# A change to a kernel

A Trainium2 kernel in raw Bass. Each change is traced through the code before it is run; then its result is given, and at the end why.

## The inputs

From the reference program:

~~~python
kernel_name = 'mk_lm_tower_d1_tok_ids256_r4_29c906'
~~~

The reference program's inputs, by name, type and shape:

~~~text
x: int32 [8, 512]
L0_tok_token_emb: float32 [8000, 64]
L0_tok_instr_emb: float32 [1024, 64]
L0_tok_arg_emb: float32 [1024, 64]
L0_tok_gamma: float32 [64]
L0_tok_beta: float32 [64]
L0_attn_Wcq: float32 [64, 96]
L0_attn_q_norm_w: float32 [96]
L0_attn_Wq_nope: float32 [96, 512]
L0_attn_Wq_rope: float32 [96, 1024]
L0_attn_Wckv: float32 [64, 32]
L0_attn_kv_norm_w: float32 [32]
L0_attn_Wk_nope: float32 [32, 512]
L0_attn_Wv: float32 [32, 512]
L0_attn_Wk_rope: float32 [64, 64]
L0_attn_W_imp: float32 [64, 1]
L0_attn_Wsel_k: float32 [64, 1536]
L0_attn_Wsel_v: float32 [64, 512]
L0_attn_Wwin_k: float32 [64, 1536]
L0_attn_Wwin_v: float32 [64, 512]
L0_attn_Wgate: float32 [64, 3]
L0_attn_Wproj: float32 [512, 64]
L0_ffn_router_w: float32 [8, 64]
L0_ffn_w1: float32 [8, 64, 64]
L0_ffn_b1: float32 [8, 64]
L0_ffn_w2: float32 [8, 64, 64]
L0_ffn_b2: float32 [8, 64]
~~~

## The kernel

This version passes the check below. Parts that the changes do not touch are left out, as marked.

~~~python
import concourse.bass as bass
from concourse import mybir
from contextlib import ExitStack
B, T, C = 8, 512, 64
P = 128
NT = T // P
TILES = B * NT
NH, NOPE, ROPE, VD = 16, 32, 64, 32
HD = NOPE + ROPE
CQ, CKV = 96, 32
KEEP = 128
QW = NOPE + ROPE + NOPE
LAT = CQ + CKV + ROPE
# ... lines 14 to 18 left out
PSCALE = 2.0 ** 15
K_ID, K_MASK, K_COS, K_SIN, K_IOTA, K_DESC, K_STK, K_END = 0, 128, 384, 704, 1024, 1152, 1164, 1228
# ... lines 21 to 25 left out
def tower(nc, d, out):
    fp32, bf16, fp16, i32 = mybir.dt.float32, mybir.dt.bfloat16, mybir.dt.float16, mybir.dt.int32
    ALU, ACT, AX = mybir.AluOpType, mybir.ActivationFunctionType, mybir.AxisListType
    ds = bass.ds
    ctx = ExitStack()
    with ctx:
        def sb(name, shape, dt=fp32):
            return ctx.enter_context(nc.sbuf_tensor(name, shape, dt))
# ... lines 34 to 38 left out
        ident = cst[:, K_ID:K_ID + P]
        cos5 = cst[:, K_COS:K_COS + 5 * ROPE].rearrange("p (t r) -> p t r", t=5)
        sin5 = cst[:, K_SIN:K_SIN + 5 * ROPE].rearrange("p (t r) -> p t r", t=5)
# ... lines 42 to 80 left out
        xn_all = sb("xn_all", [P, TILES * C])
        xnT_all = sb("xnT_all", [P, B * T])
# ... lines 83 to 95 left out
        vall = sb("vall", [P, 9, NH * VD])
# ... lines 97 to 109 left out
        xn_b = sb("xn_b", [P, NT, C])
        xnT_b = sb("xnT_b", [P, T])
# ... lines 112 to 115 left out
        k1T = sb("k1T", [P, 2, T], fp16)
# ... lines 117 to 119 left out
        qs = [sb(f"qs{i}", [P, NT, QW]) for i in range(2)]
        kk = [sb(f"kk{i}", [P, 5, P]) for i in range(2)]
        work = big[:].rearrange("p a n -> p (a n)")
        NPR, NRT, NOB = 7 * P, 2 * 5 * ROPE, NT * 3 * VD
        pr = [work[:, i * NPR:(i + 1) * NPR] for i in range(2)]
        pT = [work[:, (2 + i) * NPR:(3 + i) * NPR].bitcast(fp16).rearrange("p (c n) -> p c n", c=2) for i in range(2)]
        rt = [work[:, 4 * NPR + i * NRT:4 * NPR + (i + 1) * NRT].rearrange("p (a t r) -> p a t r", a=2, t=5)
# ... lines 127 to 136 stand in the diff
        qkinv = sb("qkinv", [P, 3])
        kfix = sb("kfix", [P, 1])
        unscale = sb("unscale", [P, 1])
# ... lines 140 to 149 left out
        S = [ps(f"S{i}", [P, 1024]) for i in range(2)]
        PT = ps("PT", [P, 1024])
        O = ps("O", [P, 512])
        X = ps("X", [P, 512])
        s = {n: sem(n) for n in [
            "ld_x", "ld_cst", "ld_w", "ld_wimp", "gathered0", "gathered1", "gathered2", "kconst",
            "dve_chain", "pool_chain", "act_chain", "pe_chain",
# ... lines 157 to 168 stand in the diff
            "ffn_h", "ffn_gelu", "ffn_cb", "ffn_hs", "ffn_y", "ffn_yT", "ffn_back", "ffn_out1", "ffn_out", "stored"]}
# ... lines 170 to 176 left out
                self.eng.wait_ge(self.sem, self.n)
# ... lines 178 to 187 stand in the diff
            return b * NX + len(LEAD)
# ... lines 189 to 191 left out
        def _(sp):
# ... lines 193 to 211 left out
            for dst, name in ((wkw_raw, "L0_attn_Wwin_k"), (wks_raw, "L0_attn_Wsel_k")):
                src = d[name].rearrange("c (h r) -> c h r", h=NH)
# ... lines 214 to 236 left out
            def load_ranks(b):
                sp.dma_start(rank_b[:], rankT[:, ds(b, 1), :].rearrange("p a t -> p (a t)")).then_inc(s["ld_rank"], 16)
            def load_rows(b):
                sp.dma_start(xnT_b[0:C], xnT_all[0:C, ds(b * T, T)]).then_inc(s["ld_xnT"], 16)
            load_latents(0)
# ... lines 242 to 259 stand in the diff
                sp.dma_start(out_v[ds(b, 1)].rearrange("a p t c -> (a p) t c"),
                             h_all[:, ds(b * NT * C, NT * C)].rearrange("p (t c) -> p t c", t=NT)).then_inc(s["stored"], 16)
            sp.wait_ge(s["stored"], 16 * B)
        @block.gpsimd
        def _(g):
            ch = Chain(g, "pool_chain")
            g.memset(ones[:], 1.0).then_inc(s["kconst"], 1)
# ... lines 267 to 273 stand in the diff
                g.memset(vh[i][:, 1, :, VD:VD + 1], 0.0).then_inc(s["ones_col"], 1)
            g.sem_inc(s["osum_done"], 2)
            g.memset(b2[:], 0.0).then_inc(s["kconst"], 1)
            g.memset(pairsel_in[:], 0.0).then_inc(s["kconst"], 1)
            g.sem_inc(s["xn_row"], 1)
            g.sem_inc(s["xn_kept"], 16)
            g.sem_inc(s["t2_up"], 32)
            g.wait_ge(s["idx_ready"], 1)
            tables = [d["L0_tok_token_emb"], d["L0_tok_instr_emb"], d["L0_tok_arg_emb"]]
            for b in range(B):
                for t in range(NT):
                    for a in range(3):
# ... lines 286 to 289 left out
                        ).then_inc(s[f"gathered{[b_lo <= b < b_hi for b_lo, b_hi in PARTS].index(True)}"], 16)
# ... lines 291 to 297 stand in the diff
                    g.tensor_tensor(krc[i], kr[:, half * hb + i], cos5[:, 0:NT, :], ALU.mult)
                    last = g.tensor_tensor(krs[i], kr[:, half * hb + i], sin5[:, 0:NT, :], ALU.mult)
# ... lines 300 to 305 left out
            g.wait_ge(s["lat_rsqrt"], 1)
# ... lines 307 to 357 stand in the diff
                g.nop(nofuse=True)
                h3 = h_all[:, ds(i * (NT * C), NT * C)].rearrange("p (t c) -> p t c", t=NT)
                g.tensor_scalar(lnr[:], lnmv[:, :, 1], 1e-5, None, ALU.add).then_inc(s["ln_pool"], 1)
# ... lines 361 to 364 left out
                g.tensor_tensor(x3, x3, lnr[:].unsqueeze(2).to_broadcast([P, NT, C]), ALU.mult).then_inc(s["xn_row"], 1)
# ... lines 366 to 383 left out
                last.then_inc(s["comb_ready"], 1)
# ... lines 385 to 409 stand in the diff
            ch.link(g.tensor_tensor(b2_rest[:], b2[:], b2_parts[:, 0, 0:C], ALU.subtract))
            ch.link(g.tensor_copy(b2_parts[:, 1, 0:C], b2_rest[:]))
            g.tensor_tensor(b2_parts[:, 2, 0:C], b2_rest[:], b2_parts[:, 1, 0:C], ALU.subtract)
            g.memset(lat_f[:, 1024:1024 + 3 * T], 0.0)
# ... lines 414 to 420 stand in the diff
            normalise(B - 1, xn_all[:, (B - 1) * NT * C:].rearrange("p (t c) -> p t c", t=NT))
            weight_parts(B - 1, B, 2)
        @block.scalar
        def _(act):
            def copy(dst, src):
                return nc.scalar.activation(dst, src, ACT.Copy)
            act.sem_inc(s["x_evac"], 1)
            act.sem_inc(s["probs_ready"], 2)
            k = 0
            for b_lo, b_hi in PARTS:
# ... lines 431 to 438 left out
                for b in range(b_lo, b_hi):
                    for k2 in range(2):
                        act.wait_ge(s["lat_psum"], 2 * b + k2 + 1)
                        src = [S[1], PT][b % 2][:, 512 * k2:512 * k2 + 2 * (LAT + 3)].rearrange("p (t c) -> p t c", t=2)
# ... lines 443 to 454 left out
            nc.scalar.activation(gate_all[:], gate_all[:], ACT.Exp).then_inc(s["gexp_out"], 1)
# ... lines 456 to 467 stand in the diff
                act.wait_ge(s["max_ready"], U + 1)
                act.wait_ge(s["pT_psum"], U + 1)
                for k, (lo, n) in enumerate(((0, n1), (4 * P, n2), (5 * P, n3))):
# ... lines 471 to 485 stand in the diff
                    if rows is not None and t == 2:
                        i = 2 if lo == 0 else 3
                        last = copy(xnT_b[0:C, i * P:(i + 1) * P], PT[0:C, 3 * P:4 * P] if lo == 0 else ZT[0:C])
# ... lines 489 to 509 stand in the diff
                        value(b + 1, (t - 2) * 2)
                    if last < 2 or t < 1:
                        probs(u + 3, (t + 3) % NT, b, U + t + 3)
                    if last == 1 and nxt is None and t == 1:
                        route_exp(0, B - 1, 1)
# ... lines 515 to 518 left out
            def value(b, i):
                act.wait_ge(s["v_psum"], b * 9 + i + 1)
                if i < 4:
# ... lines 522 to 532 stand in the diff
                    evac(k1n[:], X[:, 0:T], x)
# ... lines 534 to 553 stand in the diff
                if not first:
                    attended(2)
# ... lines 556 to 574 stand in the diff
                last_heads(b, nxt)
# ... lines 576 to 613 left out
        def _(dve):
# ... lines 615 to 667 left out
            v.tensor_copy(wrow[:, 8:9], wrow[:, 3:4]).then_inc(s["wrow_ready"], 1)
# ... lines 669 to 679 stand in the diff
            for raw, buf in ((wvw_raw, wvwh), (wvs_raw, wvsh)):
# ... lines 681 to 683 left out
            v.scalar_tensor_tensor(wvh[0:CKV, 1], wv[0:CKV], vscale[0:CKV, 1:2], wvh[0:CKV, 0], ALU.mult, ALU.subtract).then_inc(s["wv_scaled"], 1)
# ... lines 685 to 688 left out
                v.tensor_copy(buf[C:P, 1], buf[0:C, 1]).then_inc(s["wv_scaled"], 1)
# ... lines 690 to 699 left out
                v.tensor_copy(buf[C:P, 1], buf[0:C, 1]).then_inc(s["wqk_split"], 1)
# ... lines 701 to 723 left out
            for i, (b_lo, b_hi) in enumerate(PARTS):
                n0, n1 = b_lo * NT, b_hi * NT
# ... lines 726 to 754 left out
                v.scalar_tensor_tensor(cqT[0:CQ, 1, :], X[0:CQ, 0:T], 1.0, cqT[0:CQ, 0, :], ALU.mult, ALU.subtract).then_inc(s["x_low"], 1)
            def split_rows(b):
                dve.wait_ge(s["ld_xnT"], b * 16 + 16)
                v.tensor_copy(xh[0:C], xnT_b[0:C]).then_inc(s["x_rows"], 1)
                dve.wait_ge(s["x_rows"], b * 2 + 1)
                v.tensor_tensor(xh[C:P], xnT_b[0:C], xh[0:C], ALU.subtract).then_inc(s["x_rows"], 1)
            def split_selected(b, x):
                dve.wait_ge(s["x_evac"], x + 2)
                v.tensor_copy(selh[0:C], selxT[0:C]).then_inc(s["x_sel"], 1)
                dve.wait_ge(s["x_sel"], b * 2 + 1)
                v.tensor_tensor(selh[C:P], selxT[0:C], selh[0:C], ALU.subtract).then_inc(s["x_sel"], 1)
# ... lines 766 to 786 left out
            v.tensor_copy(rankT[:], S[0][:, 0:NT * B].rearrange("p (t b) -> p b t", t=NT)).then_inc(s["phaseA"], 1)
# ... lines 788 to 799 stand in the diff
                par = u % 2
                n1, n2, n3 = kblocks(t)
# ... lines 802 to 818 left out
            def value(b, i):
                dve.wait_ge(s["v_psum"], b * 9 + i + 1)
                if i < 4:
                    v.tensor_scalar(vall[:, i, :], VBANK[i % 4], qkinv[:, 2:3], None, ALU.mult).then_inc(s["v_dve"], 1)
                else:
                    v.tensor_copy(vall[:, i, :], VBANK[i % 4]).then_inc(s["v_dve"], 1)
# ... lines 825 to 834 left out
            def choose(b_lo, b_hi, step, k):
                n0, n1 = b_lo * NT, b_hi * NT
# ... lines 837 to 870 left out
            def split_keys(b, x):
# ... lines 872 to 874 left out
                v.scalar_tensor_tensor(k1T[:, 1, :], k1n[:], qkscale[:, 2:3], k1T[:, 0, :], ALU.mult, ALU.subtract).then_inc(s["k1_moved"], 1)
            def turn(b, H, p, last, nxt=None, rows=None):
# ... lines 877 to 890 stand in the diff
                    if last < 2 or t < 3:
                        take_lo(u + 1, (t + 1) % NT, U + t + 1)
                    if rows is not None and t == 1:
                        row_stats(rows)
                    if nxt is None and last == 1:
                        choose(0, B - 1, t, 1)
                    if nxt is None and last == 2 and t < 2:
                        choose(0, B - 1, t + 4, 1)
                    if nxt is not None and last == 2 and t >= 2:
                        if t == 2:
                            dve.wait_ge(s["v_split"], H + 1)
                        value(b + 1, (t - 2) * 2 + 1)
                combine(p, b, H)
# ... lines 904 to 982 left out
# ... lines 983 to 988 stand in the diff
            for a, src in enumerate((xf, instr, argsf)):
# ... lines 990 to 1040 left out
            def x_wait(x):
                pe.wait_ge(s["x_evac"], x + 1)
            def q_proj(h, x):
                x_wait(x)
                pe.nop(nofuse=True)
                for t in range(NT):
                    for c, a in ((0, 0), (0, 1), (1, 0)):
                        last = mm(X[:, t * QW:(t + 1) * QW], cqT[:, c, t * P:(t + 1) * P],
                                  wqh[:, a].rearrange("c h q -> c (h q)")[:, ds(h * QW, QW)], start=(c + a == 0), stop=(c == 1))
                last.then_inc(s["x_ready"], 1)
            def k_proj(h, x):
# ... lines 1052 to 1057 left out
                for a in range(2):
# ... lines 1059 to 1080 stand in the diff
                    x_wait(x)
                    pe.wait_ge(s["ld_lat"], b * 32 + 32)
                    for t in range(NT):
                        last = tp(X[0:CQ, t * P:(t + 1) * P], lat_b[:, t, 0:CQ], ident)
# ... lines 1085 to 1091 stand in the diff
                elif kind == "sel":
                    x_wait(x)
                    pe.wait_ge(s["onehot_ready"], b + 1)
                    for t in range(NT):
# ... lines 1096 to 1101 stand in the diff
                    pe.wait_ge(s["x_rows"], b * 2 + 2)
                    pe.wait_ge(s["x_sel"], b * 2 + 2)
                    k_proj(int(kind[2]), x)
            def scores(u, t, par, U):
# ... lines 1106 to 1119 stand in the diff
                src = pr[u % 2]
                if rows is not None and t == 1:
                    pe.wait_ge(s["xn_row"], rows + 2)
                    pe.nop(nofuse=True)
                    turn_rows(0, 2)
                    turn_rows(1, 3)
                if rows is not None and t in (0, 2):
                    pe.nop(nofuse=True)
                if rows is not None and t == 2:
                    turn_rows(2, 3)
                    turn_rows(3, 7)
                if rows is not None and t == 0:
# ... lines 1132 to 1139 stand in the diff
            def values(u, t, p, U, first):
                pe.wait_ge(s["pT_sb"], U + 2)
# ... lines 1142 to 1153 left out
                last.then_inc(s["pv_done"], 1)
            def turn(h, H, xb, p, last, b=None, nxt=None, rows=None):
# ... lines 1156 to 1180 stand in the diff
                        value(b, (t - 2) * 2)
                        value(b, (t - 2) * 2 + 1)
                    values(u, t, p, U + t, H)
            def value(b, i):
                if i >= 4 and i % 2 == 0:
                    pe.wait_ge(s["v_act"], b * 5 + (i - 4) // 2 + 1)
                if i >= 4 and i % 2 == 1:
                    pe.wait_ge(s["v_dve"], b * 4 + (i - 5) // 2 + 1)
                if i == 0:
                    pe.wait_ge(s["k1_moved"], b * 2 + 2)
                if i < 4:
                    for c, a in ((0, 0), (0, 1), (1, 0)):
                        last = mm(VBANK[i % 4], k1T[:, c, i * P:(i + 1) * P], wvh[:, a], start=(c + a == 0), stop=(c == 1))
                elif i < 8:
                    for a in range(2):
                        last = mm(VBANK[i % 4], xh[:, (i - 4) * P:(i - 3) * P], wvwh[:, a], start=(a == 0), stop=(a == 1))
                else:
                    for a in range(2):
                        last = mm(VBANK[i % 4], selh[:], wvsh[:, a], start=(a == 0), stop=(a == 1))
                last.then_inc(s["v_psum"], 1)
            def behind(b, nxt, H, first):
                def attended(c):
                    if c >= 2:
                        pe.wait_ge(s[["oT_act", "oT_dve"][c % 2]], (b - 1) * 2 + 1)
# ... lines 1205 to 1219 stand in the diff
                    attended(0)
# ... lines 1221 to 1228 stand in the diff
                    attended(3)
# ... lines 1230 to 1241 left out
                last.then_inc(s["attn_psum"], 1)
# ... lines 1243 to 1249 stand in the diff
                    pe.wait_ge(s["t2_up"], 32 * (b + 2))
                for c in chunks:
# ... lines 1252 to 1254 left out
                    half = slice((c % 2) * C, (c % 2) * C + C)
                    mm(S[c // 2][:, (c % 2) * 512:(c % 2) * 512 + 512], w1[half, c // 2].rearrange("i e o -> i (e o)"),
                       xnT_all[half, b * T:(b + 1) * T], start=True, stop=True).then_inc(s["ffn_h"], 1)
# ... lines 1258 to 1270 stand in the diff
# ... lines 1271 to 1273 left out
            with pe.Fori(0, B - 1) as b:
# ... lines 1275 to 1286 stand in the diff
            def turn_weights(k, rows):
# ... lines 1288 to 1419 left out
~~~

## The check

Each version is built for the chip and then run in the instruction-level simulator with its race detector on. The run must end, and the outputs must be finite and agree with the reference within bounds. A version can fail by a data race, a semaphore race, a deadlock, NaN or inf, wrong values, a read of memory that it has not written, or a refusal by the build. The simulator fills memory that was never written with NaN and refuses most reads of bytes that still belong to an earlier tile.

## Change 1, to the kernel above

~~~diff
--- before.py
+++ after.py
@@ -127,10 +127,10 @@
               for i in range(2)]
         obr = [work[:, 4 * NPR + 2 * NRT + i * NOB:4 * NPR + 2 * NRT + (i + 1) * NOB].rearrange("p (t k d) -> p t k d", t=NT, k=3)
                for i in range(2)]
-        qT = [sb(f"qT{i}", [P, T]) for i in range(2)]
+        qparts = sb("qparts", [P, 2, NT, QW], fp16)
+        kparts = sb("kparts", [P, 2, 5, P], fp16)
         qh = [sb(f"qh{i}", [P, 2, T], fp16) for i in range(2)]
-        kwT = [sb(f"kwT{i}", [P, T]) for i in range(2)]
-        ksT = [sb(f"ksT{i}", [P, KEEP]) for i in range(2)]
+        kh = [sb(f"kh{i}", [P, 2, 5 * P], fp16) for i in range(2)]
         vh = [sb(f"vh{i}", [P, 2, 9, VD + 1], fp16) for i in range(2)]
         wrow = sb("wrow", [P, 11])
         vscale = sb("vscale", [P, 2])
@@ -157,12 +157,12 @@
             "pos_ready", "posT", "idx_ready", "emb_summed", "var_ready", "std_ready", "xn_ready",
             "xnT_psum", "xnT_sb", "lat_psum", "lat_sb", "lat_rsqrt", "lat_done", "imp_sb", "imp_psum", "rank_ready", "rank_psum", "rank_sb",
             "gsum_psum", "gexp_in", "gexp_out", "wq_scaled", "wT_psum", "wT_sb", "wabs_psum", "wabs_sb",
-            "phaseA", "zero_rows", "wrow_ready", "wbound_psum", "wv_scaled", "wqk_split", "q_high", "q_split", "x_low", "x_rows", "x_sel", "ones_col",
+            "phaseA", "zero_rows", "wrow_ready", "wbound_psum", "wv_scaled", "wqk_split", "q_high", "q_split", "k_high", "k_split", "q_turned", "k_turned", "x_low", "x_rows", "x_sel", "ones_col",
             "ld_lat", "ld_rank", "ld_xnT", "onehot_ready", "k1_moved",
             "v_psum", "v_act", "v_dve", "v_high", "v_split",
             "scores_ready", "max_ready", "probs_ready", "pT_psum", "pT_hi", "pT_sb", "pv_done", "comb_done",
             "coef_chain", "osum_part", "osum_done",
-            "x_ready", "x_evac", "rope_tmp", "rope_q", "rope_k",
+            "x_ready", "x_evac", "rope_tq", "rope_tk", "rope_q", "rope_k",
             "oT_psum", "oT_act", "oT_dve", "attn_psum", "h_done",
             "ld_ffn", "ln_chain", "ln_stats", "ln_pool", "xn_row", "t2_psum", "t2_sb", "t2_up", "xn_kept", "rl_psum", "rl_sb",
             "rexp_in", "rexp_out", "comb", "part_chain", "comb_ready", "pairsel_ready", "cT_psum", "cT_sb",
@@ -178,10 +178,10 @@
         VBANK = [S[0][:, 0:512], S[0][:, 512:1024], S[1][:, 0:512], S[1][:, 512:1024]]
         ZT = PT[:, 7 * P:8 * P]
         TBANK = [X[0:C, :], S[0][0:C, 0:512]]
-        LEAD = ["cq", "k1", "qp0", "qp1", "sel", "kp0", "kp1", "qT0", "kT0", "sT0", "qT1"]
-        NX = (NH - 2) * 4 + 1 + len(LEAD)
+        LEAD = ["cq", "qp0", "sel", "k1", "kp0", "qp1", "kp1"]
+        NX = (NH - 2) * 2 + len(LEAD)
         def x_index(p, kind):
-            return 4 * p + ["kT", "qp", "kp", "qT"].index(kind)
+            return 2 * p + ["kp", "qp"].index(kind)
         def x_lead(kind):
             return LEAD.index(kind) - len(LEAD)
         def xbase(b):
@@ -242,18 +242,45 @@
             load_rows(0)
             sp.wait_ge(s["phaseA"], 1)
             load_ranks(0)
+            def turn_keys(par, H):
+                sp.wait_ge(s["k_split"], H + 1)
+                sp.nop(nofuse=True)
+                sp.wait_ge(s["scores_ready"], H * NT + NT)
+                sp.nop(nofuse=True)
+                sp.dma_start_transpose(out=kh[par][:].rearrange("p a (t n) -> p (a t) n", n=P),
+                                       in_=kparts[:].rearrange("p a t n -> p (a t n)")).then_inc(s["k_turned"], 16)
+            def turn_queries(par, H):
+                sp.wait_ge(s["q_split"], H + 1)
+                sp.nop(nofuse=True)
+                sp.wait_ge(s["scores_ready"], H * NT + NT)
+                sp.nop(nofuse=True)
+                sp.dma_start_transpose(out=qh[par][:].rearrange("p a (t n) -> p (a t) n", n=P),
+                                       in_=qparts[:].rearrange("p a t n -> p (a t n)")).then_inc(s["q_turned"], 16)
+            def turn_first(b):
+                turn_queries(0, b * NH)
+                turn_keys(0, b * NH)
+                turn_queries(1, b * NH + 1)
+                turn_keys(1, b * NH + 1)
             with sp.Fori(0, B - 1) as b:
-                sp.wait_ge(s["x_ready"], xbase(b) + x_lead("sel") + 1)
+                turn_first(b)
                 load_latents(b + 1)
                 load_ranks(b + 1)
-                sp.wait_ge(s["x_ready"], xbase(b) + x_index(NH - 3, "kp") + 1)
                 load_rows(b + 1)
-            for b in range(B - 1):
-                sp.wait_ge(s["xn_row"], b + 2)
-                sp.dma_start(xn_all[:, b * NT * C:(b + 1) * NT * C].rearrange("p (t c) -> p t c", t=NT), xn_b[:]).then_inc(s["xn_kept"], 16)
-                sp.wait_ge(s["rl_psum"], b + 1)
+                with sp.Fori(0, NH // 2 - 1) as hp:
+                    for par in range(2):
+                        turn_keys(par, b * NH + hp * 2 + (par + 2))
+                        turn_queries(par, b * NH + hp * 2 + (par + 2))
+            turn_first(B - 1)
+            for hp in range(NH // 2 - 1):
+                turn_keys(0, (B - 1) * NH + hp * 2 + 2)
+                turn_queries(0, (B - 1) * NH + hp * 2 + 2)
+                sp.wait_ge(s["xn_row"], hp + 2)
+                sp.dma_start(xn_all[:, hp * NT * C:(hp + 1) * NT * C].rearrange("p (t c) -> p t c", t=NT), xn_b[:]).then_inc(s["xn_kept"], 16)
+                turn_keys(1, (B - 1) * NH + hp * 2 + 3)
+                turn_queries(1, (B - 1) * NH + hp * 2 + 3)
+                sp.wait_ge(s["rl_psum"], hp + 1)
                 for half in range(2):
-                    sp.dma_start(xnT_all[half * C:half * C + C, b * T:(b + 1) * T], xnT_b[0:C]).then_inc(s["t2_up"], 16)
+                    sp.dma_start(xnT_all[half * C:half * C + C, hp * T:(hp + 1) * T], xnT_b[0:C]).then_inc(s["t2_up"], 16)
             out_v = out.rearrange("b (t p) c -> b p t c", p=P)
             with sp.Fori(0, B) as b:
                 sp.wait_ge(s["ffn_out"], b + 1)
@@ -267,7 +294,9 @@
             g.memset(wknBD[:], 0.0).then_inc(s["kconst"], 1)
             g.memset(wimp[:], 0.0).then_inc(s["kconst"], 1)
             for i in range(2):
-                g.memset(kk[i][:, :, 0:NOPE], 0.0).then_inc(s["kconst"], 1)
+                g.memset(kparts[:, i, :, 0:NOPE], 0.0).then_inc(s["kconst"], 1)
+            g.sem_inc(s["q_turned"], 16)
+            g.sem_inc(s["k_turned"], 16)
             g.memset(lat_all[:, :, LAT:LATP], 0.0).then_inc(s["kconst"], 1)
             for i in range(2):
                 g.memset(vh[i][:, 0, :, VD:VD + 1], 1.0).then_inc(s["ones_col"], 1)
@@ -291,7 +320,8 @@
             kr = lat_all[:, :, CQ + CKV:LAT].rearrange("p (b t) r -> p b t r", b=B)
             hf, hb = ROPE // 2, B // 2
             krc, krs = ([buf[i // 2].rearrange("p (b t r) -> p b t r", b=2, t=NT)[:, i % 2] for i in range(hb)]
-                        for buf in ([q[:].rearrange("p t q -> p (t q)") for q in qs], [q[:] for q in qT]))
+                        for buf in ([q[:].rearrange("p t q -> p (t q)") for q in qs],
+                                    [q[:].rearrange("p a n -> p (a n)").bitcast(fp32) for q in qh]))
             for half in range(2):
                 g.wait_ge(s["lat_sb"], B * (half + 1))
                 for i in range(hb):
@@ -307,51 +337,61 @@
             for lo, hi, f in ((0, CQ, st[:, 2, 0:TILES]), (CQ, P, st[:, 2, TILES:])):
                 g.tensor_tensor(lat_all[:, :, lo:hi], lat_all[:, :, lo:hi],
                                 f.unsqueeze(2).to_broadcast([P, TILES, hi - lo]), ALU.mult).then_inc(s["lat_done"], 1)
-            def rope(src, tmp, done, tiles, base_tmp):
+            def rope(src, tmp, part, done, tiles, n):
                 v = src[:, 0:tiles, NOPE:HD]
                 g.tensor_tensor(tmp[:, 0, 0:tiles, :], v, cos5[:, 0:tiles, :], ALU.mult)
-                g.tensor_tensor(tmp[:, 1, 0:tiles, :], v, sin5[:, 0:tiles, :], ALU.mult).then_inc(s["rope_tmp"], 1)
-                g.wait_ge(s["rope_tmp"], base_tmp)
+                g.tensor_tensor(tmp[:, 1, 0:tiles, :], v, sin5[:, 0:tiles, :], ALU.mult).then_inc(part, 1)
+                g.wait_ge(part, n)
                 hf = ROPE // 2
                 g.tensor_tensor(src[:, 0:tiles, NOPE:NOPE + hf], tmp[:, 0, 0:tiles, 0:hf], tmp[:, 1, 0:tiles, hf:ROPE], ALU.subtract)
                 g.tensor_tensor(src[:, 0:tiles, NOPE + hf:HD], tmp[:, 0, 0:tiles, hf:ROPE], tmp[:, 1, 0:tiles, 0:hf], ALU.add).then_inc(done, 1)
             def rope_q(par, b, hh, x):
                 g.wait_ge(s["x_evac"], x + 2)
-                rope(qs[par], rt[0], s["rope_q"], NT, b * (2 * NH) + hh * 2 + 1)
+                rope(qs[par], rt[0], s["rope_tq"], s["rope_q"], NT, b * NH + hh + 1)
             def rope_k(par, b, hh, x):
                 g.wait_ge(s["x_evac"], x + 2)
-                rope(kk[par], rt[1], s["rope_k"], 5, b * (2 * NH) + hh * 2 + 2)
-            def split_query(par, b, hh, x):
-                g.wait_ge(s["x_evac"], x + 2)
+                rope(kk[par], rt[1], s["rope_tk"], s["rope_k"], 5, b * NH + hh + 1)
+            def split_query(par, b, hh):
+                H = b * NH + hh
+                g.wait_ge(s["rope_q"], H + 1)
                 g.nop(nofuse=True)
-                g.tensor_copy(qh[par][:, 0, :], qT[par][:]).then_inc(s["q_high"], 1)
-                g.wait_ge(s["q_high"], b * NH + hh + 1)
+                g.wait_ge(s["q_turned"], H * 16 + 16)
                 g.nop(nofuse=True)
-                g.tensor_tensor(qh[par][:, 1, :], qT[par][:], qh[par][:, 0, :], ALU.subtract).then_inc(s["q_split"], 1)
+                g.tensor_copy(qparts[:, 0], qs[par][:]).then_inc(s["q_high"], 1)
+                g.wait_ge(s["q_high"], H + 1)
+                g.nop(nofuse=True)
+                g.tensor_tensor(qparts[:, 1], qs[par][:], qparts[:, 0], ALU.subtract).then_inc(s["q_split"], 1)
+            def split_key(par, b, hh):
+                H = b * NH + hh
+                g.wait_ge(s["rope_k"], H + 1)
+                g.nop(nofuse=True)
+                g.wait_ge(s["k_turned"], H * 16 + 16)
+                g.nop(nofuse=True)
+                g.tensor_copy(kparts[:, 0, :, NOPE:P], kk[par][:, :, NOPE:P]).then_inc(s["k_high"], 1)
+                g.wait_ge(s["k_high"], H + 1)
+                g.nop(nofuse=True)
+                g.tensor_tensor(kparts[:, 1, :, NOPE:P], kk[par][:, :, NOPE:P], kparts[:, 0, :, NOPE:P], ALU.subtract).then_inc(s["k_split"], 1)
+            def query(par, b, hh, x):
+                rope_q(par, b, hh, x)
+                split_query(par, b, hh)
+            def key(par, b, hh, x):
+                rope_k(par, b, hh, x)
+                split_key(par, b, hh)
             def branch_sum(par, b, hh):
                 g.wait_ge(s["comb_done"], b * NH + hh + 2)
                 g.wait_ge(s["osum_done"], b * NH + hh + 2)
                 g.tensor_tensor(osum[:], obr[par][:, :, 0, :], obr[par][:, :, 1, :], ALU.add).then_inc(s["osum_part"], 1)
                 g.wait_ge(s["osum_part"], b * NH + hh + 1)
                 g.tensor_tensor(o_b[:, :, ds(hh * VD, VD)], osum[:], obr[par][:, :, 2, :], ALU.add).then_inc(s["osum_done"], 1)
-            def split_values(par, b, hh):
-                V = vall[:, :, ds(hh * VD, VD)]
-                g.tensor_copy(vh[par][:, 0, :, 0:VD], V).then_inc(s["v_high"], 1)
+            def low_values(par, b, hh):
                 g.wait_ge(s["v_high"], b * NH + hh + 1)
                 g.nop(nofuse=True)
-                g.tensor_tensor(vh[par][:, 1, :, 0:VD], V, vh[par][:, 0, :, 0:VD], ALU.subtract).then_inc(s["v_split"], 1)
-            def split_first(b):
-                g.wait_ge(s["v_act"], b * 5 + 5)
-                g.wait_ge(s["v_dve"], b * 4 + 4)
-                g.nop(nofuse=True)
-                split_values(0, b, 0)
-            rope_q(0, 0, 0, xbase(0) + x_lead("qp0"))
-            rope_k(0, 0, 0, xbase(0) + x_lead("kp0"))
-            rope_q(1, 0, 1, xbase(0) + x_lead("qp1"))
-            rope_k(1, 0, 1, xbase(0) + x_lead("kp1"))
-            split_query(0, 0, 0, xbase(0) + x_lead("qT0"))
-            split_first(0)
-            split_query(1, 0, 1, xbase(0) + x_lead("qT1"))
+                g.tensor_tensor(vh[par][:, 1, :, 0:VD], vall[:, :, ds(hh * VD, VD)], vh[par][:, 0, :, 0:VD], ALU.subtract).then_inc(s["v_split"], 1)
+            query(0, 0, 0, xbase(0) + x_lead("qp0"))
+            key(0, 0, 0, xbase(0) + x_lead("kp0"))
+            query(1, 0, 1, xbase(0) + x_lead("qp1"))
+            low_values(0, 0, 0)
+            key(1, 0, 1, xbase(0) + x_lead("kp1"))
             def normalise(i, x3):
                 g.wait_ge(s["ln_stats"], i + 1)
                 g.wait_ge(s["xn_kept"], i * 16 + 16)
@@ -385,25 +425,22 @@
             def heads(b, rows=False):
                 with g.Fori(0, NH // 2 - 1) as hp:
                     for par in range(2):
-                        split_values(1 - par, b, hp * 2 + (par + 1))
-                        rope_q(par, b, hp * 2 + (par + 2), xbase(b) + hp * 8 + x_index(par, "qp"))
-                        rope_k(par, b, hp * 2 + (par + 2), xbase(b) + hp * 8 + x_index(par, "kp"))
+                        key(par, b, hp * 2 + (par + 2), xbase(b) + hp * 4 + x_index(par, "kp"))
+                        query(par, b, hp * 2 + (par + 2), xbase(b) + hp * 4 + x_index(par, "qp"))
                         if rows and par == 0:
                             normalise(hp, xn_b[:])
-                        split_query(par, b, hp * 2 + (par + 2), xbase(b) + hp * 8 + x_index(par, "qT"))
+                        low_values(1 - par, b, hp * 2 + (par + 1))
                         branch_sum(par, b, hp * 2 + par)
             with g.Fori(0, B - 1) as b:
                 heads(b)
-                split_values(1, b, NH - 1)
+                query(0, b + 1, 0, xbase(b + 1) + x_lead("qp0"))
+                low_values(1, b, NH - 1)
                 branch_sum(0, b, NH - 2)
-                rope_q(0, b + 1, 0, xbase(b + 1) + x_lead("qp0"))
-                rope_k(0, b + 1, 0, xbase(b + 1) + x_lead("kp0"))
-                rope_q(1, b + 1, 1, xbase(b + 1) + x_lead("qp1"))
+                key(0, b + 1, 0, xbase(b + 1) + x_lead("kp0"))
+                query(1, b + 1, 1, xbase(b + 1) + x_lead("qp1"))
                 branch_sum(1, b, NH - 1)
-                rope_k(1, b + 1, 1, xbase(b + 1) + x_lead("kp1"))
-                split_query(0, b + 1, 0, xbase(b + 1) + x_lead("qT0"))
-                split_first(b + 1)
-                split_query(1, b + 1, 1, xbase(b + 1) + x_lead("qT1"))
+                low_values(0, b + 1, 0)
+                key(1, b + 1, 1, xbase(b + 1) + x_lead("kp1"))
             g.wait_ge(s["ld_ffn"], 16 * 24)
             ch.link(g.memset(b2_parts[:], 0.0))
             ch.link(g.tensor_copy(b2_parts[:, 0, 0:C], b2[:]))
@@ -414,7 +451,7 @@
             ch.link(g.tensor_copy(pairsel[:], pairsel_in[:]))
             g.sem_inc(s["pairsel_ready"], 1)
             heads(B - 1, True)
-            split_values(1, B - 1, NH - 1)
+            low_values(1, B - 1, NH - 1)
             branch_sum(0, B - 1, NH - 2)
             branch_sum(1, B - 1, NH - 1)
             weight_parts(0, B - 1, 1)
@@ -456,12 +493,18 @@
             def evac(dst, src, x):
                 act.wait_ge(s["x_ready"], x + 1)
                 copy(dst, src).then_inc(s["x_evac"], 1)
-            def evac_q(par, x):
+            def evac_q(par, x, H=None):
+                if H is not None:
+                    act.wait_ge(s["q_split"], H)
                 evac(qs[par][:], X[:, 0:512].rearrange("p (t q) -> p t q", t=NT), x)
-            def evac_k(par, x):
-                act.wait_ge(s["x_ready"], x + 1)
-                nc.scalar.activation(kk[par][:, :, NOPE:P], X[:, 0:5 * HD].rearrange("p (t q) -> p t q", t=5), ACT.Copy,
-                                     scale=kfix[:]).then_inc(s["x_evac"], 1)
+            def evac_k(par, x, H=None):
+                if H is not None:
+                    act.wait_ge(s["k_split"], H)
+                evac(kk[par][:, :, NOPE:P], X[:, 0:5 * HD].rearrange("p (t q) -> p t q", t=5), x)
+            def high_values(par, b, hh):
+                act.wait_ge(s["v_dve"], b * 4 + 4)
+                act.wait_ge(s["pv_done"], (b * NH + hh) * NT - 2)
+                copy(vh[par][:, 0, :, 0:VD], vall[:, :, ds(hh * VD, VD)]).then_inc(s["v_high"], 1)
             def probs(u, t, b, U):
                 n1, n2, n3 = kblocks(t)
                 par = u % 2
@@ -471,15 +514,13 @@
                     last = nc.scalar.activation(pr[par][:, lo:lo + n], S[par][:, lo:lo + n], ACT.Exp,
                                                 bias=negm[par][:, k:k + 1], scale=-1.0)
                 last.then_inc(s["probs_ready"], 1)
-            def take_hi(u, t, U, keys=None, rows=None):
+            def take_hi(u, t, U, rows=None):
                 par = u % 2
                 n1, n2, n3 = kblocks(t)
                 act.wait_ge(s["pT_psum"], U + 3)
                 act.wait_ge(s["pv_done"], U + 1)
                 for lo, n in ((0, n1), (4 * P, P + n3)):
                     last = nc.scalar.activation(pT[par][:, 0, lo:lo + n], PT[:, lo:lo + n], ACT.Copy, scale=PSCALE)
-                    if lo > 0 and keys is not None:
-                        last = copy(keys, ZT)
                     if rows is not None and t == 1 and lo == 0:
                         act.wait_ge(s["t2_up"], rows * 32 + 32)
                         last = copy(xnT_b[0:C, 0:2 * P], PT[0:C, 2 * P:4 * P])
@@ -489,21 +530,20 @@
                     if rows is not None and t == 0 and lo == 0:
                         last = copy(logits[:, ds(rows * (NT * NE), NT * NE)], PT[:, P:P + NT * NE])
                     last.then_inc(s["pT_hi"], 1)
-            def turn(b, U, xb, p, last, nxt=None, rows=None):
+            def turn(b, h, xb, p, last, nxt=None, rows=None):
+                H = b * NH + h
+                U = H * NT
                 for t in range(NT):
                     u = p * NT + t
-                    if t == 0 and last < 2:
-                        evac(kwT[1 - p][:], X[:, 0:T], xb + x_index(0, "kT"))
-                    if t == 1 and last < 1:
-                        evac_q(p, xb + x_index(0, "qp"))
-                    if t == 2 and last < 1:
-                        evac_k(p, xb + x_index(0, "kp"))
-                    if t == 3 and last < 1:
-                        evac(qT[p][:], X[:, 0:T], xb + x_index(0, "qT"))
-                    if nxt is not None and last in (1, 2):
-                        lead(LEAD[:7], (t - 1 if last == 1 else t + 3), nxt)
+                    if t == 0 and last < 1:
+                        evac_k(p, xb + x_index(0, "kp"), H + 1)
+                        evac_q(p, xb + x_index(0, "qp"), H + 1)
+                    if t == 2 and last < 2:
+                        high_values(1 - p, b, h + 1)
+                    if nxt is not None:
+                        lead(t if last == 1 else t + 4, nxt, b * NH + NH)
                     if last < 2 or t < 3:
-                        take_hi(u + 1, (t + 1) % NT, U + t + 1, ksT[1 - p][:] if t == 0 and last < 2 else None, rows)
+                        take_hi(u + 1, (t + 1) % NT, U + t + 1, rows)
                     if nxt is not None and last == 2 and t >= 2:
                         if t == 2:
                             act.wait_ge(s["v_split"], b * NH + NH)
@@ -522,11 +562,10 @@
                     nc.scalar.activation(vall[:, i, :], VBANK[i % 4], ACT.Copy, scale=qkinv[:, 2:3]).then_inc(s["v_act"], 1)
                 else:
                     copy(vall[:, i, :], VBANK[i % 4]).then_inc(s["v_act"], 1)
-            def lead(kinds, i, nxt):
-                if not 0 <= i < len(kinds):
+            def lead(i, nxt, H=None):
+                if i >= len(LEAD):
                     return
-                kind = kinds[i]
-                x = nxt + LEAD.index(kind)
+                kind, x = LEAD[i], nxt + i
                 if kind == "cq":
                     evac(cqT[0:CQ, 0, :], X[0:CQ, 0:T], x)
                 elif kind == "k1":
@@ -534,20 +573,18 @@
                 elif kind == "sel":
                     evac(selxT[0:C], X[0:C, 0:KEEP], x)
                 elif kind[:2] == "qp":
-                    evac_q(int(kind[2]), x)
+                    evac_q(int(kind[2]), x, H)
                 elif kind[:2] == "kp":
-                    evac_k(int(kind[2]), x)
+                    evac_k(int(kind[2]), x, H)
             def behind(b, nxt, U, first):
                 def attended(c):
                     act.wait_ge(s["oT_psum"], (b - 1) * 4 + c + 1)
                     copy(oT[:, c, :], PT[:, 0:512]).then_inc(s["oT_act"], 1)
-                evac(qT[0][:], X[:, 0:T], nxt + LEAD.index("qT0"))
                 value(b, 4)
-                evac(kwT[0][:], X[:, 0:T], nxt + LEAD.index("kT0"))
                 value(b, 6)
-                evac(ksT[0][:], X[:, 0:KEEP], nxt + LEAD.index("sT0"))
                 value(b, 8)
-                evac(qT[1][:], X[:, 0:T], nxt + LEAD.index("qT1"))
+                act.wait_ge(s["v_dve"], b * 4 + 4)
+                copy(vh[0][:, 0, :, 0:VD], vall[:, :, 0:VD]).then_inc(s["v_high"], 1)
                 if not first:
                     attended(0)
                 probs(0, 0, b, U)
@@ -556,19 +593,18 @@
                 probs(1, 1, b, U + 1)
                 take_hi(0, 0, U)
                 probs(2, 2, b, U + 2)
-            for i in range(7):
-                lead(LEAD, i, 0)
+            for i in range(len(LEAD)):
+                lead(i, 0)
             value(0, 0)
             value(0, 2)
             behind(0, 0, 0, True)
             def heads(b, rows=False):
                 with act.Fori(0, NH // 2 - 1) as hp:
                     for p in range(2):
-                        turn(b, b * (NH * NT) + hp * 8 + p * NT, xbase(b) + hp * 8 + p * 4, p, 0,
-                             rows=hp if rows and p == 1 else None)
+                        turn(b, hp * 2 + p, xbase(b) + hp * 4 + p * 2, p, 0, rows=hp if rows and p == 1 else None)
             def last_heads(b, nxt):
                 for p in range(2):
-                    turn(b, b * (NH * NT) + (NH - 2 + p) * NT, xbase(b) + (NH - 2 + p) * 4, p, 1 + p, nxt)
+                    turn(b, NH - 2 + p, None, p, 1 + p, nxt)
             with act.Fori(0, B - 1) as b:
                 heads(b)
                 nxt = xbase(b + 1) - len(LEAD)
@@ -669,11 +705,12 @@
             dve.wait_ge(s["wbound_psum"], 1)
             v.tensor_scalar(vscale[:, 0:1], PT[:, 0:1], 8.0 / PSCALE, 1e-30, ALU.mult, ALU.max)
             v.tensor_scalar(qkinv[:, 0:1], PT[:, 1:2], 20.0 / PSCALE, 1e-6, ALU.mult, ALU.max)
-            v.tensor_scalar(qkinv[:, 1:2], PT[:, 2:3], 10.0 / PSCALE, 1e-30, ALU.mult, ALU.max)
+            v.tensor_scalar(qkinv[:, 1:2], PT[:, 2:3], 10.0 / PSCALE, 1e-6, ALU.mult, ALU.max)
             L(v.tensor_scalar(qkinv[:, 2:3], PT[:, 3:4], 16.0 / PSCALE, 6.0 / PSCALE, ALU.mult, ALU.add))
             v.tensor_tensor(kfix[:], qkinv[:, 0:1], qkinv[:, 1:2], ALU.mult)
             L(v.tensor_tensor(unscale[:], qkinv[:, 0:1], qkinv[:, 2:3], ALU.mult))
             v.tensor_scalar(unscale[:], unscale[:], -1.0, None, ALU.mult)
+            v.tensor_scalar(kfix[:], kfix[:], -1.0, None, ALU.mult)
             v.reciprocal(vscale[:, 1:2], vscale[:, 0:1])
             L(v.reciprocal(qkscale[:], qkinv[:]))
             v.tensor_scalar(wvh[0:CKV, 0], wv[0:CKV], vscale[0:CKV, 1:2], None, ALU.mult)
@@ -788,12 +825,12 @@
             def maxima(u, t, U):
                 par = u % 2
                 n1, n2, n3 = kblocks(t)
-                dve.wait_ge(s["scores_ready"], U + 1)
+                dve.wait_ge(s["scores_ready"], U + 9)
                 dve.nop(nofuse=True)
                 for k, (lo, n, m) in enumerate(((0, n1, mask_c[:, T - n1:T]), (4 * P, n2, mask_c[:, 0:n2]),
                                                 (5 * P, n3, mask_w[:, 2 * P - n3:2 * P]))):
                     z = S[par][:, lo:lo + n]
-                    last = v.tensor_tensor_reduce(out=z, in0=z, in1=m, scale=unscale[:] if k == 0 else -1.0, scalar=3.0e38, op0=ALU.add, op1=ALU.min,
+                    last = v.tensor_tensor_reduce(out=z, in0=z, in1=m, scale=unscale[:] if k == 0 else kfix[:], scalar=3.0e38, op0=ALU.add, op1=ALU.min,
                                                   accum_out=negm[par][:, k:k + 1])
                 last.then_inc(s["max_ready"], 1)
             def take_lo(u, t, U):
@@ -877,14 +914,13 @@
                 U = H * NT
                 for t in range(NT):
                     u = p * NT + t
-                    if nxt is not None and last == 1 and t == 1:
+                    if nxt is not None and last == 1 and t == 0:
                         low_cq(nxt + LEAD.index("cq"))
                     if nxt is not None and last == 2 and t == 1:
-                        dve.wait_ge(s["scores_ready"], U + NT)
+                        dve.wait_ge(s["scores_ready"], U + NT + 8)
                         split_keys(b + 1, nxt + LEAD.index("k1"))
                     if nxt is not None and last == 1 and t == 3:
                         split_rows(b + 1)
-                    if nxt is not None and last == 2 and t == 2:
                         split_selected(b + 1, nxt + LEAD.index("sel"))
                     if last < 2 or t < 1:
                         maxima(u + 3, (t + 3) % NT, U + t + 3)
@@ -983,6 +1019,7 @@
         def _(pe):
             mm, tp = nc.tensor.matmul, nc.tensor.transpose
             pe.sem_inc(s["pv_done"], 2)
+            pe.sem_inc(s["scores_ready"], 8)
             pe.sem_inc(s["pT_psum"], 2)
             pe.wait_ge(s["ld_cst"], 16)
             pe.wait_ge(s["pos_ready"], 1)
@@ -1059,22 +1096,6 @@
                     last = mm(X[:, NT * HD:5 * HD], selh[:], wks[:, a].rearrange("c h q -> c (h q)")[:, ds(h * HD, HD)],
                               start=(a == 0), stop=(a == 1))
                 last.then_inc(s["x_ready"], 1)
-            def q_turn(par, x, H):
-                x_wait(x)
-                pe.wait_ge(s["rope_q"], H + 1)
-                for t in range(NT):
-                    last = tp(X[:, t * P:(t + 1) * P], qs[par][:, t, :], ident)
-                last.then_inc(s["x_ready"], 1)
-            def k_turn(par, x, H):
-                x_wait(x)
-                pe.wait_ge(s["rope_k"], H + 1)
-                for t in range(NT):
-                    last = tp(X[:, t * P:(t + 1) * P], kk[par][:, t, :], ident)
-                last.then_inc(s["x_ready"], 1)
-            def s_turn(par, x, H):
-                x_wait(x)
-                pe.wait_ge(s["rope_k"], H + 1)
-                tp(X[:, 0:P], kk[par][:, 4, :], ident).then_inc(s["x_ready"], 1)
             def lead(kind, b, nxt):
                 x = nxt + LEAD.index(kind)
                 if kind == "cq":
@@ -1085,7 +1106,6 @@
                     last.then_inc(s["x_ready"], 1)
                 elif kind == "k1":
                     x_wait(x)
-                    pe.wait_ge(s["x_low"], b + 1)
                     for t in range(NT):
                         last = tp(X[:, t * P:(t + 1) * P], lat_b[:, t, CQ:LATP], ident)
                     last.then_inc(s["x_ready"], 1)
@@ -1096,6 +1116,7 @@
                         last = mm(X[0:C, 0:KEEP], xn_b[:, t, :], onehot[:, t, :], start=(t == 0), stop=(t == NT - 1))
                     last.then_inc(s["x_ready"], 1)
                 elif kind[:2] == "qp":
+                    pe.wait_ge(s["x_low"], b + 1)
                     q_proj(int(kind[2]), x)
                 elif kind[:2] == "kp":
                     pe.wait_ge(s["ld_xnT"], b * 16 + 16)
@@ -1106,14 +1127,14 @@
                 pe.wait_ge(s["probs_ready"], U + 1)
                 z = S[u % 2]
                 n1, n2, n3 = kblocks(t)
-                q = qT[par][:, t * P:(t + 1) * P]
-                for c, a in ((0, 0), (0, 1), (1, 0)):
-                    mm(z[:, 0:n1], qh[par][:, c, t * P:(t + 1) * P], k1T[:, a, 0:n1], start=(c + a == 0), stop=(c == 1))
-                mm(z[:, 4 * P:5 * P], q, ksT[par][:], start=True, stop=True)
-                mm(z[:, 5 * P:5 * P + n3], q, kwT[par][:, (t + 1) * P - n3:(t + 1) * P], start=True, stop=True).then_inc(s["scores_ready"], 1)
+                for lo, n, keys in ((0, n1, k1T[:, :, 0:n1]), (4 * P, n2, kh[par][:, :, NT * P:5 * P]),
+                                    (5 * P, n3, kh[par][:, :, (t + 1) * P - n3:(t + 1) * P])):
+                    for c, a in ((0, 0), (0, 1), (1, 0)):
+                        last = mm(z[:, lo:lo + n], qh[par][:, c, t * P:(t + 1) * P], keys[:, a, :], start=(c + a == 0), stop=(c == 1))
+                last.then_inc(s["scores_ready"], 1)
             def turn_rows(i, block):
                 return tp(PT[0:C, block * P:(block + 1) * P], xn_b[:, i, :], ident)
-            def turn_probs(u, t, U, keys=None, rows=None):
+            def turn_probs(u, t, U, rows=None):
                 pe.wait_ge(s["probs_ready"], U + 3)
                 pe.wait_ge(s["pT_sb"], U + 1)
                 n1, n2, n3 = kblocks(t)
@@ -1132,8 +1153,6 @@
                     for i in range(NT):
                         last = mm(PT[:, P + i * NE:P + (i + 1) * NE], xnT_b[:, i * P:(i + 1) * P], rwT[:], start=True, stop=True)
                     last.then_inc(s["rl_psum"], 1)
-                if keys is not None:
-                    tp(ZT, kk[keys][:, 4, :], ident)
                 for lo in list(range(0, n1, P)) + list(range(4 * P, 5 * P + n3, P)):
                     last = tp(PT[:, lo:lo + P], src[:, lo:lo + P], ident)
                 last.then_inc(s["pT_psum"], 1)
@@ -1156,25 +1175,20 @@
                 U = H * NT
                 for t in range(NT):
                     u = p * NT + t
-                    if last < 2 and t == 0:
-                        k_turn(1 - p, xb + x_index(0, "kT"), H + 1)
-                    if last < 1 and t == 1:
-                        q_proj(h + 2, xb + x_index(0, "qp"))
-                    if last < 1 and t == 2:
+                    if last < 1 and t == 0:
                         k_proj(h + 2, xb + x_index(0, "kp"))
-                    if last < 1 and t == 3:
-                        q_turn(p, xb + x_index(0, "qT"), H + 2)
-                    i = t - 1 if last == 1 else t + 3
-                    if nxt is not None and 0 <= i < 7:
+                    i = t if last == 1 else t + 4
+                    if nxt is not None and i < len(LEAD):
                         lead(LEAD[i], b, nxt)
                     if last < 2 or t < 1:
                         if t == 1:
-                            pe.wait_ge(s["x_evac"], xb + x_index(0, "kT") + 2)
-                            pe.wait_ge(s["pT_hi"], 2 * U + 4)
-                            pe.wait_ge(s["q_split"], H + 2)
+                            pe.wait_ge(s["k_turned"], H * 16 + 48)
+                            pe.wait_ge(s["q_turned"], H * 16 + 48)
                         scores(u + 3, (t + 3) % NT, p if t < 1 else 1 - p, U + t + 3)
+                    if last < 1 and t == 0:
+                        q_proj(h + 2, xb + x_index(0, "qp"))
                     if last < 2 or t < 3:
-                        turn_probs(u + 1, (t + 1) % NT, U + t + 1, 1 - p if t == 0 and last < 2 else None, rows)
+                        turn_probs(u + 1, (t + 1) % NT, U + t + 1, rows)
                     if nxt is None and last == 2 and t in (1, 2):
                         hidden(0, (2 * t - 2, 2 * t - 1))
                     if nxt is not None and last == 2 and t >= 2:
@@ -1205,15 +1219,8 @@
                     for t in range(NT):
                         last = tp(PT[:, (c % 2) * 512 + t * P:(c % 2) * 512 + (t + 1) * P], o_b[:, t, c * P:(c + 1) * P], ident)
                     last.then_inc(s["oT_psum"], 1)
-                q_turn(0, nxt + LEAD.index("qT0"), H)
-                value(b, 4)
-                value(b, 5)
-                k_turn(0, nxt + LEAD.index("kT0"), H)
-                value(b, 6)
-                value(b, 7)
-                s_turn(0, nxt + LEAD.index("sT0"), H)
-                value(b, 8)
-                q_turn(1, nxt + LEAD.index("qT1"), H + 1)
+                for i in range(4, 9):
+                    value(b, i)
                 if not first:
                     pe.wait_ge(s["osum_done"], H + 2)
                     pe.wait_ge(s["pT_sb"], H * NT + 1)
@@ -1221,8 +1228,8 @@
                     attended(1)
                 pe.wait_ge(s["v_act"], b * 5 + 5)
                 pe.wait_ge(s["v_dve"], b * 4 + 4)
-                pe.wait_ge(s["q_split"], H + 1)
-                pe.wait_ge(s["x_evac"], nxt + LEAD.index("sT0") + 2)
+                pe.wait_ge(s["k_turned"], H * 16 + 32)
+                pe.wait_ge(s["q_turned"], H * 16 + 32)
                 scores(0, 0, 0, H * NT)
                 if not first:
                     attended(2)
@@ -1243,7 +1250,7 @@
             def heads(b, rows=False):
                 with pe.Fori(0, NH // 2 - 1) as hp:
                     for p in range(2):
-                        turn(hp * 2 + p, b * NH + hp * 2 + p, xbase(b) + hp * 8 + p * 4, p, 0,
+                        turn(hp * 2 + p, b * NH + hp * 2 + p, xbase(b) + hp * 4 + p * 2, p, 0,
                              rows=hp if rows and p == 1 else None)
             def hidden(b, chunks=(0, 1, 2, 3), between=None):
                 if 0 in chunks and b < B - 1:
@@ -1258,13 +1265,13 @@
                     if c == 1 and between is not None:
                         between()
             pe.wait_ge(s["wqk_split"], 2)
-            for kind in LEAD[:4]:
+            for kind in LEAD[:2]:
                 lead(kind, 0, 0)
             pe.wait_ge(s["rank_ready"], 1)
             for t in range(NT):
                 last = tp(S[0][:, t * B:(t + 1) * B], rankm[:, t * P:(t + 1) * P], cst[0:B, 0:B])
             last.then_inc(s["rank_psum"], 1)
-            for kind in LEAD[4:7]:
+            for kind in LEAD[2:]:
                 lead(kind, 0, 0)
             pe.wait_ge(s["wv_scaled"], 3)
             pe.wait_ge(s["ones_col"], 4)
@@ -1275,12 +1282,12 @@
                 heads(b)
                 nxt = xbase(b + 1) - len(LEAD)
                 for p in range(2):
-                    turn(NH - 2 + p, b * NH + (NH - 2 + p), xbase(b) + (NH - 2 + p) * 4, p, 1 + p, b + 1, nxt)
+                    turn(NH - 2 + p, b * NH + (NH - 2 + p), None, p, 1 + p, b + 1, nxt)
                 behind(b + 1, nxt, (b + 1) * NH, False)
                 pe.wait_ge(s["h_done"], b + 1)
             heads(B - 1, True)
             for p in range(2):
-                turn(NH - 2 + p, B * NH - 2 + p, xbase(B - 1) + (NH - 2 + p) * 4, p, 1 + p)
+                turn(NH - 2 + p, B * NH - 2 + p, None, p, 1 + p)
             def part_rows(b):
                 k = (0, 4, 7)[sum(b >= e for e in (4, 7))]
                 return slice(32 * (b - k), 32 * (b - k) + 3 * NE), slice((0, 1, 2)[(0, 4, 7).index(k)] * T, (0, 1, 2)[(0, 4, 7).index(k)] * T + T)
~~~

### Trace

1. The diff, hunk by hunk.
 - Buffers: `qT`, `kwT` and `ksT` go. fp16 `qparts`, `kparts` (single) and `kh` (two) come.
 - Semaphores: `k_high`, `k_split`, `q_turned`, `k_turned`, `rope_tq`, `rope_tk`.
 - Index: `LEAD` has 7 entries; `NX` and `x_index` change.
 - SP: DMA transposes `turn_keys`, `turn_queries`, `turn_first`; loads move.
 - Pool: memset of `kparts`, initial 16s, `krs` in `qh`, fp16 splits, `low_values`.
 - ACT: `evac_k` and `evac_q` get waits; `high_values`; new copy into `vh[0]` in `behind`.
 - DVE: `kfix` negated and used as scale; `scores_ready` offset 8; splits move.
 - PE: PE transposes of q and k go; `scores` uses `kh`; lead order changes.

2. Space. Removed per partition: 4096 + 4096 + 1024 = 9216 B. Added: `qparts` 2048, `kparts` 2560, `kh` 5120 = 9728 B. Growth is 512 B and the total cannot be formed.

3. X indices. `NX = 14*2 + 7 = 35`, `xbase(b) = 35b + 7`. The head loop uses `hp*4 + p*2` plus 0 or 1, so 28 values for 7 trips, ending at `xbase(b)+27`; `nxt = xbase(b+1) - 7 = xbase(b)+28`. PE and ACT both issue kp then qp, and both issue lead i = t in head 14 and i = t+4 in head 15. This closes.

4. Transposes. `in_` is [128, 1280], `out` is [128, 10, 128]; block (a t) of the input becomes `kh[d, a, t*128+n]`, which `scores` reads. The dtype is 2 bytes, the destination is SBUF, the issuer is SP, and 128 partitions is a multiple of 16, as the Trainium skill's DMA page asks. All transposes come from the one SP stream, so its warning about two streams does not apply. Columns 0:32 of `kparts` come from the memset, 32:128 from `split_key`.

5. Do partial DMA increments mix on `q_turned`? Pool adds 16. The split for H=1 waits 32, which is DMA 0 complete, and `turn_queries(1, 1)` waits `q_split` 2, which follows. One DMA is in flight per semaphore. PE for H=0 waits 32; at t == 1 of head H it waits `H*16 + 48`, the DMA of H+1. `kparts` is the same. Closed.

6. Can `kh[par]` be overwritten while in use? `scores_ready` starts at 8, and head H waits `H*4 + 4`, so `(H-1)*4` real scores, heads 0 to H-2. For H=2 that is 12, hence head 0's four. `maxima` waits `U + 9`, and `split_keys` waits `U + NT + 8`. Consistent.

7. `qs` and `kk`. `evac_q` for head h+2 waits `q_split` H+1, the split of head h with that parity. For the next batch it waits `b*NH+NH`, all sixteen heads. Pool reaches those without the new batch. At head H, t = 0, PE does `k_proj`, then `scores`, needing `probs_ready` U+4, while ACT has already given U+5; then `q_proj`. ACT stopping in `evac_q` closes no cycle.

8. SP loads. `load_latents(b+1)` follows `turn_first(b)`, whose last `turn_keys` needs `k_split` of head 1, after kp1's evacuation, so after cq, sel and k1 on PE. `load_rows(b+1)` once waited for the last kp; `split_rows(b)` has read `xnT_b` by then. Whether `k_proj` reads `xnT_b` stands in left-out lines. In the last batch `xn_row` hp+2 comes from `normalise(hp)`, which Pool reaches after the query for head 2hp+2, already serviced by SP. `rl_psum` hp+1 comes in turn 2hp+1, whose needed heads are turned. No cycle.

9. Lead order. `low_cq` reads X after cq; qp0 waits `x_low` b+1 before overwriting X. kp0 in head 15 at t = 0 waits `x_rows` and `x_sel`, done by DVE in head 14 at t == 3, after sel at t = 2. Where `onehot_ready` is raised, and the DVE prologue order of `split_keys(0)` and one-hot, are left out.

10. Scores. Three products per block in order; the 4P and 5P blocks share one PSUM bank but each group finishes before the next `start=True`. The q and k scales are undone by `kfix = -(q0*q1)`; its in-place negation follows the `L(...)` link. The masks' magnitudes are left out.

11. Values, steady state. `high_values` for head H+1 waits `pv_done` `(H+1)*4 - 2 = 4H + 2`, which with initial 2 is all of head H-1, the last user of `vh[1-p]`. Reads of `vall` written by ACT are also covered: PE waited `v_act` `b*5 + 5` before its scores, and ACT has since waited on PE. Closed.

12. Values, in `behind`. ACT runs
 `value(b, 4)`, `value(b, 6)`, `value(b, 8)`,
 `act.wait_ge(s["v_dve"], b * 4 + 4)`,
 `copy(vh[0][:, 0, :, 0:VD], vall[:, :, 0:VD])`.
 Who wrote `vall`? DVE wrote the odd blocks and ACT the even ones. The wait covers DVE's four. Is ACT's own block 8 complete? It raises `v_act` to `b*5 + 5`, and no ACT wait names `v_act`.

13. Is that covered through another engine? For b = 0, DVE's fourth increment is block 7 and depends on PE's value 7, which waits `v_dve` 2. PE's value 8 waits `v_act` `(8-4)//2 + 1 = 3`, covering blocks 0, 2 and 4. Then ACT's wait on `v_psum` 9 carries those three back. Blocks 6 and 8 have no completion edge to the copy. PE's wait `v_act` 5 comes after `value(b, 8)`, and nothing from it reaches ACT before the copy.

14. Does ACT's queue order suffice? ScalarE's queue is strict FIFO, but that is issue and start order. The Trainium skill, on VectorE's DRAIN, states that a same-engine read after write is not safe without a semaphore; it measured stale tail columns read by a VectorE copy and stale ScalarE accumulator results used as the next scale. For a plain ScalarE tile read it gives no separate measurement. The kernel waits on its own engine's increment for such reads elsewhere: `q_high`, `x_rows`, `rope_tq`. The removed `split_first` waited on both `v_act` and `v_dve`; the new reader kept only `v_dve`. The wait between writer and reader is a sequencer matter and does not complete block 8.

15. Weighing. Semaphore counts, X indices, the single staging buffers and the transposes close. The open point certain in program order is the read of `vall[:, 6]` and `vall[:, 8]` by ACT after its own writes, first met in the prologue's `behind(0, 0, 0, True)`. Nothing orders the write's completion before the read, so a data race is the likeliest first failure. A second possibility is a deadlock from the unseen DVE prologue order. The version would survive if the detector takes one ACT instruction's write as complete at the next one's start.

Verdict before the run: it fails with a data race (chance of passing: 42 in 100).

### Result

The version failed with a data race.

~~~text
RaceCondition: Single-core race (core 0)
READ(vall) without proper synchronization with prior op WRITE(vall) which is Activation instruction #123, but this READ is only synchronized with Activation instructions through #122.
Prior Instruction I-1526 : ACT Activation wait:S[v_psum]>=7 out=[dt.float32@vall_set+3072:[[4608, 128], [1, 512]]] in=[dt.float32@S1_set:[[1024, 128], [1, 512]], 0, 1, 0] func=ActivationFunctionType.Copy  update:S[v_act]++1
Current Instruction I-1530 : ACT Activation wait:S[v_dve]>=4 out=[dt.float16@vh0_set:[[594, 128], [33, 9], [1, 32]]] in=[dt.float32@vall_set:[[4608, 128], [512, 9], [1, 32]], 0, 1, 0] func=ActivationFunctionType.Copy  update:S[v_high]++1
~~~

## Trying a fix

Steps 12 to 14 found this fault. I-1526 writes `vall` at byte 3072, block 6, and raises `v_act`; I-1530 is the `vh[0]` copy in `behind`, waiting only for `v_dve` 4. Writer #123 lies beyond #122. It needs ACT's own `v_act` count, `b * 5 + 5`.

~~~diff
--- before.py
+++ after.py
@@ -584,4 +584,6 @@
                 value(b, 6)
                 value(b, 8)
+                act.wait_ge(s["v_act"], b * 5 + 5)
+                act.nop(nofuse=True)
                 act.wait_ge(s["v_dve"], b * 4 + 4)
                 copy(vh[0][:, 0, :, 0:VD], vall[:, :, 0:VD]).then_inc(s["v_high"], 1)
~~~

ACT writes blocks 0, 2, 4, 6 and 8, so `v_act` reaches `b * 5 + 5` before the copy, without any help from a later instruction, and no deadlock follows. `high_values` is already covered through PE's wait for the same count. No buffer grows. The remaining risk is a second fault that this race hid, above all the earlier `sel` lead against the left-out place of `onehot_ready`, or wrong values from the new scales. Chance of passing: 71 in 100.

The patched version passed the check.

The run confirms that `act.wait_ge(s["v_act"], b * 5 + 5)` satisfies the race detector and that no second failure hid behind the race; the patched version was not run on a chip. The patch cures the fault by ordering ACT's writes before its read. One detail before the patch is wrong: the 3072 in the message counts elements, not bytes. A block of `vall` holds 512 fp32 elements, so element 3072 starts block 6, while byte 3072 would lie inside block 1. The added `act.nop(nofuse=True)` was not tested alone, so its need is not proven. The printed code shows no other place to mend.

## Why change 1 failed

The deciding rule, that issue order on one engine does not order a write before a read, comes from the message. The Trainium skill's VectorE page agrees for DVE and for a ScalarE accumulator result used as scale; whether this tile read would come out wrong on a chip is unclear. Before the change Pool was the reader of `vall`, and its two waits, on `v_act` and `v_dve`, covered both writers.

The trace in hindsight. The verdict was right. Step 13 decided it with "Blocks 6 and 8 have no completion edge to the copy"; step 12 found the missing `v_act` wait, and step 15 placed it in the prologue. The result settles step 15's doubt whether the detector takes a write as complete at the next start on its queue; it does not. Step 15's possible deadlock and step 9's DVE order rested on left-out lines. The patched version keeps that order and ran to the end. What the race would do on a chip stays open.

To carry over. When a read moves to an engine that itself wrote part of the buffer, check that all of those writes are complete before the read, by a wait on that engine's own completion semaphore, by an explicit drain of that engine, or by an edge through other engines, traced to the exact instruction it covers.
